# A change to a kernel

A Trainium2 kernel in raw Bass. Each change is traced through the code before it is run; then its result is given, and at the end why.

## The inputs

From the reference program:

~~~python
kernel_name = 'mk_macaron_d1_jaxref_r8_83ef56'
~~~

The reference program's inputs, by name, type and shape:

~~~text
L0_attn_x: float32 [8, 512, 128]
L0_attn_wq: float32 [128, 128]
L0_attn_bq: float32 [128]
L0_attn_wk: float32 [128, 128]
L0_attn_bk: float32 [128]
L0_attn_wv: float32 [128, 128]
L0_attn_bv: float32 [128]
L0_attn_wo: float32 [128, 128]
L0_attn_bo: float32 [128]
L0_attn_gamma: float32 [128]
L0_attn_beta: float32 [128]
L0_ffn_router_w: float32 [64, 128]
L0_ffn_w_gate: float32 [64, 128, 96]
L0_ffn_w_up: float32 [64, 128, 96]
L0_ffn_w_down: float32 [64, 96, 128]
L0_ffn_ws_gate_up: float32 [128, 192]
L0_ffn_ws_down: float32 [96, 128]
~~~

## The kernel

This version passes the check below. Parts that the changes do not touch are left out, as marked.

~~~python
from contextlib import ExitStack
import concourse.bass as bass
from concourse import mybir
F32 = mybir.dt.float32
BF16 = mybir.dt.bfloat16
U32 = mybir.dt.uint32
ALU = mybir.AluOpType
ACT = mybir.ActivationFunctionType
X = mybir.AxisListType.X
P = 128
def macaron_kernel(nc, x_in, wq, bq, wk, bk, wv, bv, wo, bo, gamma, beta,
                   router_w, w_gate, w_up, w_down, ws_gate_up, ws_down, out):
    B, S, D = x_in.shape
    T = B * S
    NT = T // P
    E, _, F = w_gate.shape
    K8, C = 8, 64
    NP2 = E // 2
    GT = 4
    NG = NT // GT
    NACC = 4
    ACC = T + C
    XW = D + E
    H, HD = 16, 8
    HS = S // H
    NH = P // HS
    NPART = 3
    NR = NPART * NPART * HD
    MR = P - 2
    SCALE = float(HD) ** -0.5
    LN_EPS = 1e-5
    NBUF = 4
    NPB = 8
    AW = 19072
    assert 2 * NACC == NPB and NH * HS == P and C * 2 == P and T % (P * GT) == 0
    x_rows = x_in.rearrange("b s d -> (b s) d")
    out_rows = out.rearrange("b s d -> (b s) d")
    xw_dram = [nc.dram_tensor(f"dispatch_rows{p}", [T, XW], F32, kind="Internal").ap() for p in range(2)]
    parts_dram = nc.dram_tensor("qk_parts", [4, 2 * NPART, P, P], BF16, kind="Internal").ap()
    ctx_dram = nc.dram_tensor("ctx", [4, P, 512], F32, kind="Internal").ap()
    acc_dram = [nc.dram_tensor(f"routed_sums{p}", [NACC * ACC, D], F32, kind="Internal").ap() for p in range(2)]
    with ExitStack() as ctx:
        def sb(name, shape, dt=F32):
            return ctx.enter_context(nc.sbuf_tensor(name, shape, dt))
        def sem(name):
            return ctx.enter_context(nc.semaphore(name))
        def wait(eng, s, value):
            if isinstance(s, Event):
                s, value = s.sem, value + s.base
            if isinstance(value, int) and value <= 0:
                return
            eng.wait_ge(s, value)
        def wait_each(eng, *waits):
            ready, taken = [], []
            for s, value in waits:
                if isinstance(s, Event):
                    s, value = s.sem, value + s.base
                if not isinstance(value, int):
                    count = eng.alloc_register()
                    eng.reg_mov(count, value)
                    taken.append(count)
                    value = count
                elif value <= 0:
                    continue
                ready.append((s, value))
            for s, value in ready:
                eng.wait_ge(s, value)
            for count in taken:
                eng.free_register(count)
        def wait_apart(eng, *waits):
            wait_each(eng, (s_cst, 1), *waits)
        x_sb = sb("x_sb", [P, NT, D])
        z_sb = sb("z_sb", [P, NT * D])
        xT_all = z_sb[:]
        wg_sb = sb("wg_sb", [P, E, F])
        wu_sb = sb("wu_sb", [P, E, F])
        wd_sb = sb("wd_sb", [F, E, D])
        wsgu_sb = sb("wsgu_sb", [P, 2 * F])
        wsd_sb = sb("wsd_sb", [F, D])
        rw_sb = sb("rw_sb", [E, D])
        rwT = sb("rwT", [P, E])
        ident = sb("ident", [P, P])
        identb = sb("identb", [P, P], BF16)
        zeros = sb("zeros", [P, 10 * D])
        keyt = sb("keyt", [P, NT])
        slot_c = sb("slot_c", [P, 1])
        acc_off = sb("acc_off", [P, NP2])
        stats = sb("stats", [P, NT, 6])
        mv = sb("mv", [P, NT, 2])
        rstd = sb("rstd", [P, NT])
        xn_sb = sb("xn_sb", [P, 2, GT, D])
        arena = sb("arena", [P, AW])
        used = [0]
        def carve(words, start=None):
            if start is not None:
                used[0] = start
            a = used[0]
            used[0] += words
            assert used[0] <= AW, used[0]
            return arena[:, a:a + words]
        xT_r = [carve(GT * P) for _ in range(2)]
        d_r = [carve(GT * E) for _ in range(2)]
        e_r = [carve(GT * E) for _ in range(2)]
        top_r = [carve(GT * K8) for _ in range(2)]
        w_r = [carve(GT * E) for _ in range(2)]
        m_r = [carve(GT) for _ in range(2)]
        den_r = [carve(GT) for _ in range(2)]
        key = carve(NT * E)
        KT = carve(NT * E)
        cand = carve(C)
        merged = carve(2 * C)
        slots = carve(C)
        kc = carve(NP2)
        tokf = carve(NP2)
        emp = carve(NP2)
        gidx = carve(NP2).bitcast(U32)
        sidx = carve(NP2).bitcast(U32)
        NGB = 16
        gat = [carve(XW) for _ in range(NGB)]
        gT = [carve(2 * P) for _ in range(2)]
        sil = [carve(4 * C) for _ in range(2)]
        hid = [carve(4 * C) for _ in range(2)]
        NYB = 4
        y_r = [carve(D) for _ in range(NYB)]
        shh = [carve(GT * P) for _ in range(2)]
        QC = H * P
        q_st = [carve(QC // 2, 0 if i == 0 else None).bitcast(BF16) for i in range(NBUF)]
        k_st = [carve(QC // 2).bitcast(BF16) for i in range(NBUF)]
        p_r = [carve(H * HS) for _ in range(NPB)]
        v_all = carve(NBUF * NH * 4 * 32)
        v_r = [v_all[:, i * NH * 128:(i + 1) * NH * 128].rearrange("p (g k c) -> p g k c", g=NH, k=4) for i in range(NBUF)]
        acc_r = p_r
        shs = [xT_r[0], xT_r[1]]
        shu = [acc_r[0], acc_r[1]]
        shy = [acc_r[2], acc_r[3]]
        xn_r = [carve(P) for _ in range(2)]
        xTt_r = [carve(P) for _ in range(2)]
        qk_r = [carve(2 * P) for _ in range(2)]
        res_r = [carve(2 * P) for _ in range(2)]
        part_r = [carve(3 * P).bitcast(BF16) for _ in range(2)]
        ctx_r = [carve(H * HS) for _ in range(2)]
        num_r = [carve(P) for _ in range(2)]
        den2_r = [carve(P) for _ in range(2)]
        cT_r = [carve(P) for _ in range(2)]
        mx_r = [carve(NH * 4) for _ in range(2)]
        mhl_r = [carve(NH * 4).bitcast(BF16) for _ in range(2)]
        mT_r = [carve(2 * P).bitcast(BF16)[0:8, :] for _ in range(2)]
        def heads(stack, rows, g):
            return stack[rows, :].rearrange("r (c g) -> r c g", g=NH)[:, :, g]
        wqk_raw = sb("wqk_raw", [P, 2 * D])
        wqk_sb = sb("wqk_sb", [P, 2 * D])
        wv_sb = sb("wv_sb", [P, D])
        wo_sb = sb("wo_sb", [P, D])
        bqk_sb = sb("bqk_sb", [P, 2])
        bv_sb = sb("bv_sb", [P, 32])
        bo_sb = sb("bo_sb", [P, D])
        gamma_sb = sb("gamma_sb", [P, D])
        beta_sb = sb("beta_sb", [P, D])
        statz = sb("statz", [P, NT, 6])
        mvz = sb("mvz", [P, NT, 2])
        rstdz = sb("rstdz", [P, NT])
        negm = sb("negm", [P, NT])
        psum = ctx.enter_context(nc.psum_tensor("psum", [P, 8 * 512], F32))
        bank = [psum[:, i * 512:(i + 1) * 512] for i in range(8)]
        s_x = [sem(f"x_loaded{c}") for c in range(4)]
        s_wr = sem("router_loaded")
        s_wsh = sem("shared_loaded")
        s_wexp = sem("experts_loaded")
        s_cst = sem("constants_ready")
        s_cst1 = sem("constants_step")
        s_zero = sem("zeros_ready")
        s_rwp = sem("router_transposed")
        s_rws = sem("router_copied")
        s_acc0 = [sem(f"sums_zeroed{p}") for p in range(2)]
        s_out = sem("out_stored")
        totals = dict(stats_done=NT, var_ready=NT, eps_added=1, std_ready=1, rstd_ready=1,
                      xn_ready=NG, xT_in_psum=NG, xT_copied=2 * NG, logits_in_psum=NG, row_max=NG, shifted_logits=NT,
                      top8_found=NT, top8_marked=NT, keys_ready=NG, exp_ready=NG, masked_exp=NG, exp_sum=NG,
                      exp_recip=NG, weights_ready=NG, keys_transposed=4, keys_copied=4, list_step=38,
                      slots_transposed=1, indices_ready=1, shared_up_in_psum=NG, shared_up_copied=NG, shared_silu=NG, shared_hidden=NG,
                      shared_out_in_psum=NG, shared_out_copied=NG, shared_added=NG, x_centered=NG, slotsT_in_psum=NP2 // 2, slotsT_copied=NP2 // 2,
                      gate_up_in_psum=NP2 // 2, silu_ready=NP2 // 2, hidden_ready=NP2 // 2, y_in_psum=NP2 // 2,
                      y_weighted=2 * NP2, sums_step=2 * NG, sums_paired=NG, sums_added=NG)
        for i in range(2):
            totals[f"xn_stored{i}"] = totals[f"weights_stored{i}"] = 16 * NG // 2
            totals[f"scattered{i}"] = 16 * NP2 // 2
            totals[f"sums_loaded{i}"] = 16 * NACC * NG // 2
        for i in range(NGB):
            totals[f"gathered{i}"] = 16 * NP2 // NGB
        ffn_sems = {name: sem(name) for name in totals}
        class Event:
            def __init__(self, name, p):
                self.sem, self.base = ffn_sems[name], p * totals[name]
        class Ffn:
            def __init__(self, p):
                n = lambda s: Event(s, p)
                self.p = p
                self.stat, self.aggr, self.sd, self.rs = n("stats_done"), n("var_ready"), n("std_ready"), n("rstd_ready")
                self.ve = n("eps_added")
                self.xn, self.xtp, self.xts = n("xn_ready"), n("xT_in_psum"), n("xT_copied")
                self.lg, self.mx, self.d = n("logits_in_psum"), n("row_max"), n("shifted_logits")
                self.top, self.rep, self.key = n("top8_found"), n("top8_marked"), n("keys_ready")
                self.ex, self.es, self.den = n("exp_ready"), n("masked_exp"), n("exp_sum")
                self.rden, self.w = n("exp_recip"), n("weights_ready")
                self.cen = n("x_centered")
                self.xns = [n(f"xn_stored{i}") for i in range(2)]
                self.ws = [n(f"weights_stored{i}") for i in range(2)]
                self.ktp, self.kts = n("keys_transposed"), n("keys_copied")
                self.rnd = n("list_step")
                self.slp = n("slots_transposed")
                self.idx = n("indices_ready")
                self.shp, self.shs, self.shh = n("shared_up_in_psum"), n("shared_silu"), n("shared_hidden")
                self.shc = n("shared_up_copied")
                self.sho, self.shy, self.shx = n("shared_out_in_psum"), n("shared_out_copied"), n("shared_added")
                self.gat = [n(f"gathered{i}") for i in range(NGB)]
                self.gtp, self.gts = n("slotsT_in_psum"), n("slotsT_copied")
                self.gu, self.sil, self.hid = n("gate_up_in_psum"), n("silu_ready"), n("hidden_ready")
                self.y, self.ys = n("y_in_psum"), n("y_weighted")
                self.sca = [n(f"scattered{i}") for i in range(2)]
                self.accl = [n(f"sums_loaded{i}") for i in range(2)]
                self.pair = n("sums_paired")
                self.add, self.acca = n("sums_step"), n("sums_added")
        ffns = [Ffn(0), Ffn(1)]
        s_watt = sem("att_weights_loaded")
        s_wqk = sem("wqk_permuted")
        s_vini = sem("v_ring_filled")
        s_kini = sem("k_stacks_filled")
        s_vst = sem("v_ring_step")
        a_xc = sem("a_x_centered")
        a_stat, a_aggr, a_ve, a_sd, a_rs = sem("a_stats"), sem("a_var"), sem("a_eps"), sem("a_std"), sem("a_rstd")
        a_xn = sem("a_xn_ready")
        a_zb = sem("a_residual_ready")
        a_xb = sem("a_x_plus_beta")
        a_use = sem("a_misc_written")
# ... lines 235 to 255 left out
        def use(kind, t):
            if isinstance(t, int):
                return where[kind, t]
            return 5 * t + (where[kind, 10] - 50)
        def lap(n, r, ring, per):
            return n * (per // ring) + (per - r * (per // ring))
        block = ctx.enter_context(nc.Block())
        @block.sync
        def _(sp):
            for c in range(4):
                part = slice(c * NT // 4, (c + 1) * NT // 4)
                sp.dma_start(x_sb[:, part, :], x_rows.rearrange("(i p) d -> p i d", p=P)[:, part, :]).then_inc(s_x[c], 16)
            sp.dma_start(rw_sb[:], router_w).then_inc(s_wr, 16)
            sp.dma_start(wsgu_sb[:], ws_gate_up).then_inc(s_wsh, 16)
            sp.dma_start(wsd_sb[:], ws_down).then_inc(s_wsh, 16)
            sp.wait_ge(s_zero, 1)
            def zero_sums(p, part=0, parts=1):
                z = acc_dram[p].rearrange("(c p r) d -> c p (r d)", p=P, r=10)
                for c in range(part, z.shape[0], parts):
                    sp.dma_start(z[c], zeros[:]).then_inc(s_acc0[p], 16)
            sp.dma_start(wv_sb[:], wv).then_inc(s_watt, 16)
            sp.dma_start(wo_sb[:], wo.rearrange("(j d) n -> d j n", d=HD)).then_inc(s_watt, 16)
            for i, (w, b) in enumerate(((wq, bq), (wk, bk))):
                sp.dma_start(wqk_raw[:, i * D:(i + 1) * D], w).then_inc(s_watt, 16)
                sp.dma_start(bqk_sb[:, i:i + 1], b.rearrange("(j d o) -> d j o", d=HD, o=1), allow_slow_non_contiguous=True).then_inc(s_watt, 16)
            for jj in range(4):
                sp.dma_start(bv_sb[jj * 32:(jj + 1) * 32, :].rearrange("p (k d) -> p k d", k=4),
                             bv.rearrange("(o k jj d) -> jj o k d", o=1, k=4, jj=4)[jj].to_broadcast([32, 4, HD]))\
                  .then_inc(s_watt, 16)
            for t, b in ((bo_sb, bo), (gamma_sb, gamma), (beta_sb, beta)):
                sp.dma_start(t[:], b.rearrange("(o c) -> o c", o=1).to_broadcast([P, D])).then_inc(s_watt, 16)
            zero_sums(0, 0, 3)
            def ffn(f):
                rows = xw_dram[f.p].rearrange("(i p) c -> p i c", p=P)
                def store(g, r):
                    wait(sp, f.xn, g + 1)
                    sp.dma_start(rows[:, bass.ds(g * GT, GT), 0:D], xn_sb[:, r, :, :]).then_inc(f.xns[r].sem, 16)
                def store_w(g, r):
                    wait(sp, f.w, g + 1)
                    sp.dma_start(rows[:, bass.ds(g * GT, GT), D:XW], w_r[r].rearrange("p (i e) -> p i e", i=GT))\
                      .then_inc(f.ws[r].sem, 16)
                store(0, 0)
                store(1, 1)
                store_w(0, 0)
                if f.p == 0:
                    zero_sums(0, 1, 3)
                with sp.Fori(1, NG // 2) as i:
                    for r in range(2):
                        store(2 * i + r, r)
                        store_w(2 * i + (r - 1), 1 - r)
                store_w(NG - 1, 1)
                if f.p == 0:
                    zero_sums(0, 2, 3)
                    for w, t in ((w_gate, wg_sb), (w_up, wu_sb), (w_down, wd_sb)):
                        sp.dma_start(t[:], w.rearrange("e k n -> k e n")).then_inc(s_wexp, 16)
                wait(sp, f.shx, NG)
                wait(sp, f.sca[0], 16 * (NP2 // 2))
                wait(sp, f.sca[1], 16 * (NP2 // 2))
                accs = acc_dram[f.p].rearrange("(a t) d -> a t d", a=NACC)[:, 0:T, :].rearrange("a (i p) d -> a p i d", p=P)
                def load(g, r):
                    wait(sp, f.acca, g - 1)
                    for a in range(NACC):
                        sp.dma_start(acc_r[r * NACC + a].rearrange("p (i d) -> p i d", i=GT),
                                     accs[a, :, bass.ds(g * GT, GT), :]).then_inc(f.accl[r].sem, 16)
                def store_out(g):
                    wait(sp, f.acca, g + 1)
                    sp.dma_start(out_rows.rearrange("(i p) d -> p i d", p=P)[:, bass.ds(g * GT, GT), :],
                                 x_sb[:, bass.ds(g * GT, GT), :]).then_inc(s_out, 16)
                load(0, 0)
                load(1, 1)
                with sp.Fori(1, NG // 2) as i:
                    for r in range(2):
                        load(2 * i + r, r)
                        if f.p == 1:
                            store_out(2 * i + (r - 2))
                if f.p == 1:
                    store_out(NG - 2)
                    store_out(NG - 1)
                    sp.wait_ge(s_out, 16 * NG)
            def attention():
                def max_rows(t, r):
                    sp.wait_ge(a_read, use("m", t) + 1)
                    sp.dma_start(q_st[r][MR:P, :].rearrange("h (q c) -> h q c", q=4), mT_r[r % 2])\
                      .then_inc(a_mrow[r], 16)
                def stack_store(t, r):
                    sp.wait_ge(a_parts, t + 1)
                    sp.dma_start(parts_dram[r].rearrange("c p t -> p c t"),
                                 part_r[r % 2].rearrange("p (c t) -> p c t", t=P)).then_inc(a_pst, 16)
                def stack_load(t, r):
                    wait_each(sp, (a_ST, 16 * (t - 3)), (a_pst, 16 * t + 16))
                    parts = parts_dram[r].rearrange("c p t -> c (p t)")
                    for a in range(NPART):
                        rows = slice(a * NPART * HD, (a + 1) * NPART * HD)
                        sp.dma_start(q_st[r][rows, :], parts[a:a + 1].to_broadcast([NPART, P * P])).then_inc(a_stk[r], 16)
                    sp.dma_start(k_st[r][0:NR, :], parts[NPART:2 * NPART].rearrange("(o c) x -> o (c x)", o=1)
                                 .to_broadcast([NPART, NPART * P * P])).then_inc(a_stk[r], 16)
                def ctx_store(t, r):
                    sp.wait_ge(a_cx, t + 1)
                    sp.dma_start(ctx_dram[r], ctx_r[r % 2]).then_inc(a_cst, 16)
                def ctx_load(t, r):
                    wait_each(sp, (a_use, use("o", t - 2) + 1 if not isinstance(t, int) or t >= 2 else 0),
                              (a_cst, 16 * t + 16))
                    for k, dst in enumerate((num_r, den2_r)):
                        src = ctx_dram[r].rearrange("(g x) c -> g (x c)", g=NH)[:, k * HD * 512:(k + 1) * HD * 512]
                        sp.dma_start(dst[r % 2].rearrange("p (g s) -> p g s", g=NH),
                                     src.rearrange("g (p s) -> p g s", s=HS)).then_inc(a_cd[r % 2], 16)
                sp.wait_ge(s_vini, 2)
                sp.wait_ge(s_kini, 1)
                for t in range(3):
                    stack_store(t, t)
                    stack_load(t, t)
                stack_store(3, 3)
                max_rows(0, 0)
                def step(n, r, end=NT):
                    mid = not isinstance(n, int)
                    if mid or n + 3 < end:
                        stack_load(n + 3, (r + 3) % NBUF)
                    if mid or n + 1 < end:
                        max_rows(n + 1, (r + 1) % NBUF)
                    if mid or n >= 1:
                        ctx_store(n - 1, (r - 1) % NBUF)
                    if mid or n + 4 < end:
                        stack_store(n + 4, r)
                    if mid or n >= 1:
                        ctx_load(n - 1, (r - 1) % NBUF)
                for n in range(NBUF):
                    step(n, n)
                    zero_sums(1, n, NBUF)
                with sp.Fori(1, NT // NBUF - 1) as i:
                    for r in range(NBUF):
                        step(NBUF * i + r, r)
                for n in range(NT - NBUF, NT):
                    step(n, n % NBUF)
                ctx_store(NT - 1, (NT - 1) % NBUF)
                ctx_load(NT - 1, (NT - 1) % NBUF)
            ffn(ffns[0])
            attention()
            ffn(ffns[1])
        @block.gpsimd
        def _(pool):
            pool.memset(zeros[:], 0.0).then_inc(s_zero, 1)
            pool.memset(ident[:], 0.0).then_inc(s_cst1, 1)
            pool.memset(identb[:], 0.0).then_inc(s_cst1, 1)
            pool.wait_ge(s_cst1, 2)
            for t in (ident, identb):
                pool.affine_select(out=t[:], in_=t[:], compare_op=ALU.not_equal, fill=1.0, base=0,
                                   pattern=[[-1, P]], channel_multiplier=1).then_inc(s_cst, 1)
            f32 = dict(allow_small_or_imprecise_dtypes=True)
            pool.iota(keyt[:], pattern=[[-P, NT]], base=T, channel_multiplier=-1, **f32).then_inc(s_cst, 1)
            for half in range(2):
                rows = slice(half * C, (half + 1) * C)
                pool.wait_ge(s_cst, 3 + 2 * half)
                pool.iota(slot_c[rows, :], pattern=[[0, 1]], base=0, channel_multiplier=1, **f32).then_inc(s_cst, 1)
                pool.iota(acc_off[rows, :], pattern=[[0, NP2 // 2], [2 * ACC, 2]], base=half * ACC,
                          channel_multiplier=0, **f32).then_inc(s_cst, 1)
            def ffn(f):
                def normalise(g, r):
                    xn = xn_sb[:, r, :, :]
                    wait(pool, f.xns[r], 16 * ((g - r) // 2) if isinstance(g, int) else 8 * (g - r))
                    wait(pool, f.xtp, g - 1)
                    pool.tensor_tensor(xn, x_sb[:, bass.ds(g * GT, GT), :],
                                       mv[:, bass.ds(g * GT, GT), 0:1].to_broadcast([P, GT, D]),
                                       ALU.subtract).then_inc(f.cen.sem, 1)
                    wait(pool, f.cen, g + 1)
                    pool.tensor_tensor(xn, xn, rstd[:, bass.ds(g * GT, GT)].unsqueeze(2).to_broadcast([P, GT, D]),
                                       ALU.mult).then_inc(f.xn.sem, 1)
                pool.wait_ge(s_cst, 7)
                wait(pool, f.rs, 1)
                normalise(0, 0)
                normalise(1, 1)
                with pool.Fori(1, NG // 2) as i:
                    for r in range(2):
                        normalise(2 * i + r, r)
                def shared_mul(g, r):
                    wait(pool, f.shx, g - 1)
                    wait(pool, f.shs, g + 1)
                    wait(pool, f.shc, g + 1)
                    wait(pool, f.sho, g - 1)
                    pool.tensor_tensor(shh[r][0:F, :], shs[r][0:F, :], shu[r][0:F, :], ALU.mult).then_inc(f.shh.sem, 1)
                def shared_add(g, r):
                    wait(pool, f.shh, g + 2 if not isinstance(g, int) or g + 2 < NG else NG)
                    wait(pool, f.shy, g + 1)
                    xs = x_sb[:, bass.ds(g * GT, GT), :]
                    pool.tensor_tensor(xs, xs, shy[r].rearrange("p (i d) -> p i d", i=GT), ALU.add).then_inc(f.shx.sem, 1)
                shared_mul(0, 0)
                shared_mul(1, 1)
                shared_add(0, 0)
                with pool.Fori(1, NG // 2) as i:
                    for r in range(2):
                        shared_mul(2 * i + r, r)
                        shared_add(2 * i + (r - 1), 1 - r)
                shared_add(NG - 1, 1)
                wait(pool, f.shx, NG)
                wait(pool, f.idx, 1)
                for r in range(2):
                    wait(pool, f.xns[r], 16 * (NG // 2))
                    wait(pool, f.ws[r], 16 * (NG // 2))
                pool.wait_ge(s_acc0[f.p], 16 * (NACC * ACC // (P * 10)))
                def gather(k):
                    wait(pool, f.ys, 4 * ((k - NGB) // 2 + 1) if k >= NGB else 0)
                    pool.indirect_dma_start(out=gat[k % NGB], out_offset=None, in_=xw_dram[f.p],
                                            in_offset=bass.IndirectOffsetOnAxis(ap=gidx[:, k:k + 1], axis=0),
                                            ).then_inc(f.gat[k % NGB].sem, 16)
                LEAD = 12
                for k in range(LEAD):
                    gather(k)
                for k in range(NP2):
                    if k + LEAD < NP2:
                        gather(k + LEAD)
                    wait(pool, f.ys, 4 * (k // 2) + 2 * (k % 2) + 2)
                    wait(pool, f.sca[k % 2], 16 * (k // 2))
                    pool.indirect_dma_start(out=acc_dram[f.p], in_=y_r[k % NYB], in_offset=None,
                                            out_offset=bass.IndirectOffsetOnAxis(ap=sidx[:, k:k + 1], axis=0),
                                            compute_op=ALU.add).then_inc(f.sca[k % 2].sem, 16)
                def pair(g, r):
                    wait(pool, f.accl[r], 16 * NACC * ((g - r) // 2 + 1) if isinstance(g, int)
                                 else 8 * NACC * (g - r) + 16 * NACC)
                    a, b = acc_r[r * NACC + NACC - 2], acc_r[r * NACC + NACC - 1]
                    pool.tensor_tensor(a, a, b, ALU.add).then_inc(f.pair.sem, 1)
                if f.p == 1:
                    with pool.Fori(0, NG // 2) as i:
# ... lines 477 to 487 left out
            def clear_stacks():
                wait(pool, ffns[0].ys, 2 * NP2)
                for i in range(NBUF):
                    ins = pool.memset(q_st[i][:, :], 0.0)
                ins.then_inc(s_vini, 1)
                pool.memset(v_all, 0.0).then_inc(s_vst, 1)
                pool.wait_ge(s_vst, 1)
                pool.memset(v_all.rearrange("p (a c) -> p a c", c=32)[:, :, HD:2 * HD], 1.0).then_inc(s_vini, 1)
                pool.wait_ge(s_vini, 2)
            def center(t, r):
                xt = x_sb[:, bass.ds(t, 1), :].rearrange("p a d -> p (a d)")
                wait(pool, a_rs, 1 if isinstance(t, int) else 0)
                wait(pool, a_use, use("x", t - 2) + 1 if not isinstance(t, int) or t >= 2 else 0)
                pool.tensor_tensor(xn_r[r % 2], xt, mv[:, bass.ds(t, 1), 0].to_broadcast([P, D]), ALU.subtract)\
                    .then_inc(a_xc, 1)
                pool.wait_ge(a_xc, t + 1)
                pool.tensor_tensor(xn_r[r % 2], xn_r[r % 2], rstd[:, bass.ds(t, 1)].to_broadcast([P, D]), ALU.mult)\
                    .then_inc(a_xn, 1)
                pool.wait_ge(a_xn, t + 1)
                pool.tensor_tensor(z_sb[:, bass.ds(t * P, P)], xn_r[r % 2], bo_sb[:], ALU.add).then_inc(a_zb, 1)
                pool.tensor_tensor(xt, xt, beta_sb[:], ALU.add).then_inc(a_xb, 1)
            def split(t, r):
                p1, p2, p3 = [part_r[r % 2].rearrange("p (qk c t) -> p c qk t", qk=2, c=3)[:, c] for c in range(3)]
# ... lines 511 to 523 left out
                def prep(t, r):
                    center(t, r)
                    split(t, r)
# ... lines 527 to 541 left out
        def _(dve):
            def variance(first, last, stat, aggr, ve):
                inc = lambda ins, s: ins.then_inc(s.sem if isinstance(s, Event) else s, 1)
                for i in range(first, last):
                    wait(dve, stat, i + 1)
                    inc(dve.bn_aggr(mv[:, i, :], stats[:, i, :]), aggr)
                wait(dve, aggr, last)
                inc(dve.tensor_scalar(rstd[:, first:last], mv[:, first:last, 1], LN_EPS, None, ALU.add), ve)
            def inverse_std(first, last, count, sd, rs):
                wait(dve, sd, count)
                dve.reciprocal(rstd[:, first:last], rstd[:, first:last])\
                   .then_inc(rs.sem if isinstance(rs, Event) else rs, 1)
                wait(dve, rs, count)
            def v_copy(t, r):
                dve.wait_ge(a_use, use("v", t) + 1)
                wait(dve, a_PV, 4 * (t - 3))
                b = bv_sb[:].rearrange("p (k c) -> p k c", k=4).unsqueeze(1).to_broadcast([P, NH, 4, HD])
                dve.tensor_tensor(v_r[r][:, :, :, 0:HD], bank[7][:, 0:P].rearrange("p (g k c) -> p g k c", g=NH, k=4),
                                  b, ALU.add).then_inc(a_read, 1)
            def ffn(f):
                variance(0, NT, f.stat, f.aggr, f.ve)
                inverse_std(0, NT, 1, f.sd, f.rs)
                def route(g, r):
# ... lines 565 to 570 left out
                    dve.tensor_reduce(m_r[r], lg, X, ALU.max).then_inc(f.mx.sem, 1)
                    wait(dve, f.mx, g + 1)
                    for j in range(GT):
                        dve.tensor_scalar(d[:, j, :], lg[:, j, :], m_r[r][:, j:j + 1], -88.0,
                                          ALU.subtract, ALU.max).then_inc(f.d.sem, 1)
                    for j in range(GT):
                        wait_apart(dve, (f.d, g * GT + j + 1))
                        dve.max(top[:, j, :], d[:, j, :]).then_inc(f.top.sem, 1)
                    for j in range(GT):
                        wait_apart(dve, (f.top, g * GT + j + 1), (f.ex, g + 1))
                        dve.match_replace(d[:, j, :], top[:, j, :], d[:, j, :], 1.0).then_inc(f.rep.sem, 1)
                    wait(dve, f.rep, GT * (g + 1))
                    dve.scalar_tensor_tensor(out=kk[:, bass.ds(g * GT, GT), :], in0=d, scalar=0.5,
                                             in1=keyt[:, bass.ds(g * GT, GT)].unsqueeze(2).to_broadcast([P, GT, E]),
                                             op0=ALU.is_gt, op1=ALU.mult).then_inc(f.key.sem, 1)
                    dve.scalar_tensor_tensor(out=e_r[r], in0=d_r[r], scalar=0.5, in1=e_r[r],
                                             op0=ALU.is_gt, op1=ALU.mult).then_inc(f.es.sem, 1)
                    wait(dve, f.es, g + 1)
                    dve.tensor_reduce(den_r[r], e, X, ALU.add).then_inc(f.den.sem, 1)
                    wait(dve, f.den, g + 1)
                    dve.reciprocal(den_r[r], den_r[r]).then_inc(f.rden.sem, 1)
                    wait(dve, f.rden, g + 1)
                    wait(dve, f.ws[r], 16 * ((g - r) // 2) if isinstance(g, int) else 8 * (g - r))
                    dve.scalar_tensor_tensor(out=w_r[r].rearrange("p (j e) -> p j e", j=GT), in0=e, scalar=0.5,
                                             in1=den_r[r].unsqueeze(2).to_broadcast([P, GT, E]),
                                             op0=ALU.mult, op1=ALU.mult).then_inc(f.w.sem, 1)
                dve.wait_ge(s_cst, 7)
                route(0, 0)
                route(1, 1)
                with dve.Fori(1, NG // 2) as i:
                    for r in range(2):
                        route(2 * i + r, r)
                step = [0]
                def link(ins):
                    step[0] += 1
                    ins.then_inc(f.rnd.sem, 1)
                    wait(dve, f.rnd, step[0])
                def top_list(dst, src):
                    for c in range(0, C, 8):
                        link(dve.max(dst[:, c:c + 8], src))
                        if c + 8 < C:
                            link(dve.match_replace(src, dst[:, c:c + 8], src, 0.0))
                wait(dve, f.kts, 4)
                top_list(cand, KT)
                link(dve.tensor_copy(merged[0:E, 0:C], cand[0:E, :]))
                link(dve.tensor_copy(merged[0:E, C:2 * C], cand[E:2 * E, :]))
                top_list(slots[0:E, :], merged[0:E, :])
                wait(dve, f.slp, 1)
                both = bank[6][0:C, 0:E].rearrange("c (k two) -> c k two", two=2)
                link(dve.tensor_copy(kc[0:C, :], both[:, :, 0]))
                link(dve.tensor_copy(kc[C:P, :], both[:, :, 1]))
                link(dve.tensor_scalar(tokf, kc, -1.0, float(T), ALU.mult, ALU.add))
                link(dve.tensor_scalar(gidx, tokf, float(T - 1), None, ALU.min))
                link(dve.tensor_scalar(emp, kc, 0.0, slot_c[:, 0:1], ALU.is_equal, ALU.mult))
                link(dve.tensor_tensor(emp, emp, acc_off[:], ALU.add))
                dve.tensor_tensor(sidx, tokf, emp, ALU.add).then_inc(f.idx.sem, 1)
                def hidden(q):
                    r = q % 2
                    wait(dve, f.sil, q + 1)
                    wait(dve, f.y, q - 1)
                    dve.tensor_tensor(hid[r][0:F, :], sil[r][0:F, :], bank[2 + r][0:F, 4 * C:8 * C],
                                      ALU.mult).then_inc(f.hid.sem, 1)
                hidden(0)
                for q in range(NP2 // 2):
                    r = q % 2
                    if q + 1 < NP2 // 2:
                        hidden(q + 1)
                    wait(dve, f.y, q + 1)
                    for j in range(2):
                        k = 2 * q + j
                        wait(dve, f.sca[k % 2], 16 * ((k - NYB) // 2 + 1) if k >= NYB else 0)
                        for half in range(2):
                            rows = slice(half * C, (half + 1) * C)
                            col = D + 2 * k + half
                            dve.tensor_scalar(y_r[k % NYB][rows, :], bank[4 + r][rows, j * D:(j + 1) * D],
                                              gat[k % NGB][rows, col:col + 1], None, ALU.mult).then_inc(f.ys.sem, 1)
                def add(g, r):
                    xs = x_sb[:, bass.ds(g * GT, GT), :]
                    for a in range(NACC - 1):
                        if a == 0:
                            wait(dve, f.accl[r], 16 * NACC * ((g - r) // 2 + 1) if isinstance(g, int)
                                        else 8 * NACC * (g - r) + 16 * NACC)
                        else:
                            wait(dve, f.add, 2 * g + a)
                        if a == NACC - 2:
                            wait(dve, f.pair, g + 1)
                        src = acc_r[r * NACC + a].rearrange("p (i d) -> p i d", i=GT)
                        ins = dve.tensor_tensor(xs, xs, src, ALU.add)
                        ins.then_inc((f.add if a < NACC - 2 else f.acca).sem, 1)
                def next_stats(g):
                    wait(dve, f.acca, g + 1)
                    for j in range(GT):
                        dve.bn_stats(stats[:, bass.ds(g * GT + j, 1), :].rearrange("p a c -> p (a c)"),
                                     x_sb[:, bass.ds(g * GT + j, 1), :].rearrange("p a d -> p (a d)")).then_inc(a_stat, 1)
                if f.p == 1:
                    with dve.Fori(0, NG // 2) as i:
                        for r in range(2):
                            add(2 * i + r, r)
                    return
                for i in range(NBUF):
                    if i == 2:
                        wait(dve, f.sca[0], 16 * (NP2 // 2))
                        wait(dve, f.sca[1], 16 * (NP2 // 2))
                    ins = dve.memset(k_st[i][:, :], -1.0)
                ins.then_inc(s_kini, 1)
                dve.wait_ge(s_watt, 16 * 13)
                for i in range(2):
                    dve.tensor_copy(wqk_sb[:, i * D:(i + 1) * D].rearrange("k (d j) -> k d j", d=HD),
                                    wqk_raw[:, i * D:(i + 1) * D].rearrange("k (j d) -> k d j", d=HD)).then_inc(s_wqk, 1)
                for g in range(NG):
                    add(g, g % 2)
                    next_stats(g)
                    if g == 0:
# ... lines 684 to 690 left out
            def attention():
                variance(GT, NT, a_stat, a_aggr, a_ve)
                inverse_std(GT, NT, 2, a_sd, a_rs)
                def row_max(t, r, p):
                    dve.wait_ge(a_S, 8 * t + (p + 1))
                    src = psum[:, (p % 2) * 1024:(p % 2) * 1024 + 1024].rearrange("p (a k) -> p a k", a=2)
                    dve.tensor_reduce(mx_r[r % 2][:, 2 * p:2 * p + 2], src, X, ALU.max).then_inc(a_mx, 1)
                def max_high(t, r):
                    dve.wait_ge(a_mx, 8 * t + 8)
                    hl = mhl_r[r % 2].rearrange("p (g h q) -> p g h q", g=NH, h=2)
                    mx = mx_r[r % 2].rearrange("p (g q) -> p g q", g=NH)
                    dve.tensor_copy(hl[:, :, 0, :], mx).then_inc(a_hi, 1)
                def max_low(t, r):
                    dve.wait_ge(a_hi, t + 1)
                    hl = mhl_r[r % 2].rearrange("p (g h q) -> p g h q", g=NH, h=2)
                    mx = mx_r[r % 2].rearrange("p (g q) -> p g q", g=NH)
                    dve.tensor_tensor(hl[:, :, 1, :], mx, hl[:, :, 0, :], ALU.subtract).then_inc(a_hl, 1)
                def ctx_div(t, r):
                    dve.wait_ge(a_cd[r % 2], lap(t, r % 2, 2, 16 * 2))
                    dve.reciprocal(den2_r[r % 2], den2_r[r % 2]).then_inc(a_rc, 1)
                    dve.wait_ge(a_rc, t + 1)
                    wait(dve, a_use, use("o", t - 2) + 1 if not isinstance(t, int) or t >= 2 else 0)
                    dve.tensor_tensor(cT_r[r % 2], num_r[r % 2], den2_r[r % 2], ALU.mult).then_inc(a_ct, 1)
                def z_add(t):
                    dve.wait_ge(a_use, use("o", t) + 1)
                    dve.wait_ge(a_zb, t + 1)
                    z = z_sb[:, bass.ds(t * P, P)]
                    dve.tensor_tensor(z, bank[7][:, 0:P], z, ALU.add).then_inc(a_read, 1)
                def z_stats(t):
                    dve.wait_ge(a_read, use("o", t) + 1)
                    dve.bn_stats(statz[:, bass.ds(t, 1), :].rearrange("p a c -> p (a c)"),
                                 z_sb[:, bass.ds(t * P, P)]).then_inc(a_zs, 1)
# ... lines 723 to 761 left out
                dve.wait_ge(a_za, NT)
                dve.tensor_scalar(rstdz[:], mvz[:, :, 1], LN_EPS, None, ALU.add).then_inc(a_zve, 1)
                dve.wait_ge(a_zsd, 1)
                dve.reciprocal(rstdz[:], rstdz[:]).then_inc(a_zrs, 1)
# ... lines 766 to 769 left out
                for g in range(NG):
                    z = z_sb[:, g * GT * P:(g + 1) * GT * P].rearrange("p (i d) -> p i d", i=GT)
                    xs = x_sb[:, g * GT:(g + 1) * GT, :]
                    dve.wait_ge(a_fin1, g + 1)
                    dve.tensor_tensor(xs, xs, z, ALU.add).then_inc(a_fin, 1)
                    dve.wait_ge(a_fin, g + 1)
                    for t in range(g * GT, (g + 1) * GT):
# ... lines 777 to 787 left out
        def _(act):
            def ffn(f):
                wait(act, f.ve, 1)
                act.activation(rstd[:], rstd[:], ACT.Sqrt).then_inc(f.sd.sem, 1)
                def route(g, r):
                    wait(act, f.xtp, g + 1)
                    wait(act, f.lg, g - 1)
                    act.activation(xT_r[r], bank[r][:], ACT.Copy).then_inc(f.xts.sem, 1)
                    act.activation(xT_all[:, bass.ds(g * (GT * P), GT * P)], bank[r][:], ACT.Copy).then_inc(f.xts.sem, 1)
                    wait(act, f.d, GT * (g + 1))
                    wait(act, f.w, g - 1)
                    act.activation(e_r[r], d_r[r], ACT.Exp).then_inc(f.ex.sem, 1)
                route(0, 0)
                route(1, 1)
                with act.Fori(1, NG // 2) as i:
                    for r in range(2):
                        route(2 * i + r, r)
                for b in range(4):
                    wait(act, f.ktp, b + 1)
                    act.activation(KT[:, b * 512:(b + 1) * 512], bank[4 + b][:], ACT.Copy).then_inc(f.kts.sem, 1)
                def shared_up(g, r):
                    wait(act, f.shp, g + 1)
                    wait(act, f.shh, g - 1)
                    act.activation(shs[r][0:F, :], bank[r][0:F, :], ACT.Silu).then_inc(f.shs.sem, 1)
                    act.activation(shu[r][0:F, :], bank[2 + r][0:F, :], ACT.Copy).then_inc(f.shc.sem, 1)
                def shared_out(g, r):
                    wait(act, f.sho, g + 1)
                    wait(act, f.shx, g - 1)
                    act.activation(shy[r], bank[4 + r][:], ACT.Copy, scale=0.5).then_inc(f.shy.sem, 1)
                shared_up(0, 0)
                shared_up(1, 1)
                shared_out(0, 0)
                with act.Fori(1, NG // 2) as i:
                    for r in range(2):
                        shared_up(2 * i + r, r)
                        shared_out(2 * i + (r - 1), 1 - r)
                shared_out(NG - 1, 1)
                for q in range(NP2 // 2):
                    r = q % 2
                    wait(act, f.gtp, q + 1)
                    wait(act, f.gu, q - 1)
                    act.activation(gT[r], bank[r][:, 0:2 * P], ACT.Copy).then_inc(f.gts.sem, 1)
                    wait(act, f.gu, q + 1)
                    wait(act, f.hid, q - 1)
                    act.activation(sil[r][0:F, :], bank[2 + r][0:F, 0:4 * C], ACT.Silu).then_inc(f.sil.sem, 1)
            def attention():
                def std(first, last, count):
                    act.wait_ge(a_ve, count)
                    act.activation(rstd[:, first:last], rstd[:, first:last], ACT.Sqrt).then_inc(a_sd, 1)
                std(0, GT, 1)
                def xT_copy(t, r):
                    act.wait_ge(a_use, use("x", t) + 1)
                    act.activation(xTt_r[r % 2], bank[7][:, 0:P], ACT.Copy).then_inc(a_read, 1)
                def qk_copy(t, r):
                    act.wait_ge(a_use, use("q", t) + 1)
                    wait(act, a_parts, t - 1)
                    for i in range(2):
                        ins = act.activation(qk_r[r % 2][:, i * P:(i + 1) * P].rearrange("p (s g) -> p g s", g=NH),
                                             bank[7][:, i * P:(i + 1) * P].rearrange("p (g s) -> p g s", g=NH),
                                             ACT.Identity, bias=bqk_sb[:, i:i + 1])
                    ins.then_inc(a_read, 1)
                def max_copy(t, r):
                    act.wait_ge(a_use, use("m", t) + 1)
                    if not isinstance(t, int) or t >= 2:
                        act.wait_ge(a_mrow[(r - 2) % NBUF], lap(t - 2, (r - 2) % NBUF, NBUF, 16))
                    act.activation(mT_r[r % 2].rearrange("m (c g) -> m g c", g=NH),
                                   bank[7][0:8, 0:2 * P].bitcast(BF16).rearrange("m (g c) -> m g c", g=NH),
                                   ACT.Copy).then_inc(a_read, 1)
                def ctx_copy(t, r):
                    act.wait_ge(a_PV, 4 * t + 4)
                    if not isinstance(t, int) or t >= 2:
                        act.wait_ge(a_cd[r % 2], lap(t - 2, r % 2, 2, 16 * 2))
                    act.activation(ctx_r[r % 2], bank[6][:, :], ACT.Copy).then_inc(a_cx, 1)
# ... lines 861 to 900 left out
        def _(pe):
            def ffn(f):
                def route(g, r):
                    wait(pe, f.xn, g + 1)
                    wait(pe, f.xts, 2 * (g - 1))
                    for j in range(GT):
                        ins = pe.transpose(bank[r][:, j * P:(j + 1) * P], xn_sb[:, r, j, :], ident[:])
                    ins.then_inc(f.xtp.sem, 1)
                    wait(pe, f.xts, 2 * g + 1)
                    wait(pe, f.d, GT * (g - 1))
                    for j in range(GT):
                        ins = pe.matmul(bank[2 + r][:, j * E:(j + 1) * E], xT_r[r][:, j * P:(j + 1) * P], rwT[:],
                                        start=True, stop=True)
                    ins.then_inc(f.lg.sem, 1)
# ... lines 915 to 926 left out
                def up(g, r):
                    wait(pe, f.shc, g - 1)
                    pe.matmul(bank[r][0:F, :], wsgu_sb[:, 0:F], xT_all[:, bass.ds(g * (GT * P), GT * P)],
                              start=True, stop=True)
                    pe.matmul(bank[2 + r][0:F, :], wsgu_sb[:, F:2 * F], xT_all[:, bass.ds(g * (GT * P), GT * P)],
                              start=True, stop=True).then_inc(f.shp.sem, 1)
                def down(g, r):
                    wait(pe, f.shh, g + 1)
                    wait(pe, f.shy, g - 1)
                    for j in range(GT):
                        ins = pe.matmul(bank[4 + r][:, j * D:(j + 1) * D], shh[r][0:F, j * P:(j + 1) * P], wsd_sb[:],
                                        start=True, stop=True)
                    ins.then_inc(f.sho.sem, 1)
# ... lines 940 to 953 left out
                def slots_t(q):
                    r = q % 2
                    wait(pe, f.gts, q - 1)
                    for j in range(2):
                        k = 2 * q + j
                        wait(pe, f.gat[k % NGB], 16 * (k // NGB + 1))
                        ins = pe.transpose(bank[r][:, j * P:(j + 1) * P], gat[k % NGB][:, 0:D], ident[:])
                    ins.then_inc(f.gtp.sem, 1)
                def down_e(q):
# ... lines 963 to 965 left out
                    for j in range(2):
                        for half in range(2):
                            e = 4 * q + 2 * j + half
                            rows = slice(half * C, (half + 1) * C)
                            ins = pe.matmul(bank[4 + r][rows, j * D:(j + 1) * D],
                                            hid[r][0:F, (2 * j + half) * C:(2 * j + half + 1) * C], wd_sb[:, e, :],
                                            start=True, stop=True)
# ... lines 973 to 975 left out
                slots_t(0)
                for q in range(NP2 // 2):
                    r = q % 2
                    wait(pe, f.gts, q + 1)
# ... lines 980 to 984 left out
                    ins.then_inc(f.gu.sem, 1)
                    if q + 1 < NP2 // 2:
                        slots_t(q + 1)
                    if q:
                        down_e(q - 1)
                down_e(NP2 // 2 - 1)
            pe.wait_ge(s_cst, 2)
            pe.wait_ge(s_wr, 16)
            pe.transpose(bank[0][:, 0:E], rw_sb[:], ident[0:E, 0:E]).then_inc(s_rwp, 1)
            pe.wait_ge(s_rws, 1)
            def attention():
                def misc(kind, t):
                    i = use(kind, t)
                    wait(pe, a_read, i)
                def xT(t, r):
                    pe.wait_ge(a_xn, t + 1)
                    misc("x", t)
                    pe.transpose(bank[7][:, 0:P], xn_r[r % 2], ident[:]).then_inc(a_use, 1)
                def qk(t, r):
                    misc("q", t)
                    for i in range(2):
                        ins = pe.matmul(bank[7][:, i * P:(i + 1) * P], wqk_sb[:, i * D:(i + 1) * D], xTt_r[r % 2],
                                        start=True, stop=True)
                    ins.then_inc(a_use, 1)
                def v(t, r):
                    misc("v", t)
                    for g in range(NH):
                        for jj in range(4):
                            ins = pe.matmul(bank[7][jj * 32:(jj + 1) * 32, g * 32:(g + 1) * 32],
                                            xTt_r[r % 2][:, g * HS:(g + 1) * HS],
                                            wv_sb[:].rearrange("e (k jj d) -> e jj k d", k=4, jj=4)[:, jj, :, :],
                                            start=True, stop=True, tile_position=(0, jj * 32))
                    ins.then_inc(a_use, 1)
                def maxT(t, r):
                    pe.wait_ge(a_hl, t + 1)
                    misc("m", t)
                    for g in range(NH):
                        ins = pe.transpose(bank[7][0:8, g * P // 2:(g + 1) * P // 2].bitcast(BF16),
                                           mhl_r[r % 2][:, 8 * g:8 * g + 8], identb[:])
                    ins.then_inc(a_use, 1)
                def proj(t, r):
                    pe.wait_ge(a_ct, t + 1)
                    misc("o", t)
                    pe.matmul(bank[7][:, 0:D], cT_r[r % 2], wo_sb[:], start=True, stop=True).then_inc(a_use, 1)
                def scores(t, r, tau):
                    g, qt = tau // 4, tau % 4
                    if tau == 0:
                        pe.wait_ge(a_stk[r], lap(t, r, NBUF, 16 * (NPART + 1)))
                    if tau % 2 == 0:
                        wait(pe, a_mx, 8 * t + (tau // 2 - 1))
                    rows = slice(0, MR)
                    ins = pe.matmul(bank[tau % 4][:, :], heads(q_st[r], rows, g)[:, qt * P:(qt + 1) * P],
                                    heads(k_st[r], rows, g), start=True, stop=True)
                    if tau % 2:
                        ins.then_inc(a_S, 1)
                def scores_t(t, r, tau):
                    kt, g = tau // 4, tau % 4
                    if tau == 0:
                        pe.wait_ge(a_mrow[r], lap(t, r, NBUF, 16))
                    wait(pe, a_P, 16 * t + (tau - 1))
                    rows = slice(0, P)
                    keys = heads(k_st[r], rows, g)[:, kt * P:(kt + 1) * P]
                    pe.matmul(bank[4 + tau % 2][:, :], keys, heads(q_st[r], rows, g), start=True, stop=True)\
                      .then_inc(a_ST, 1)
                def pv(t, r, kt):
                    pe.wait_ge(a_P, 16 * t + (4 * kt + 4))
                    if kt == 0:
                        wait(pe, a_cx, t)
                        pe.wait_ge(a_read, use("v", t) + 1)
                    for g in range(NH):
                        ins = pe.matmul(bank[6][32 * g:32 * g + 32, :], v_r[r][:, g, kt, :], p_r[(4 * kt + g) % NPB],
                                        start=(kt == 0), stop=(kt == 3), tile_position=(0, 32 * g))
                    ins.then_inc(a_PV, 1)
# ... lines 1058 to 1078 left out
                pe.wait_ge(s_wqk, 2)
                wait(pe, ffns[0].ys, 2 * NP2)
                def prep(t):
                    xT(t, t)
                    qk(t, t)
                    if t < 3:
                        v(t, t)
# ... lines 1086 to 1107 left out
_INS = ["L0_attn_x", "L0_attn_wq", "L0_attn_bq", "L0_attn_wk", "L0_attn_bk", "L0_attn_wv", "L0_attn_bv", "L0_attn_wo",
        "L0_attn_bo", "L0_attn_gamma", "L0_attn_beta", "L0_ffn_router_w", "L0_ffn_w_gate", "L0_ffn_w_up",
        "L0_ffn_w_down", "L0_ffn_ws_gate_up", "L0_ffn_ws_down"]
def kernel(**inputs):
# ... lines 1112 to 1116 left out
    for name in _INS:
        a = np.ascontiguousarray(inputs[name])
        arrays[f"in_{name}"] = a
        args.append(nc.dram_tensor(f"in_{name}", a.shape, mybir.dt.from_np(a.dtype), kind="ExternalInput").ap())
    out = nc.dram_tensor("out_x", inputs["L0_attn_x"].shape, F32, kind="ExternalOutput").ap()
# ... lines 1122 to 1125 left out
~~~

## The check

Each version is built for the chip and then run in the instruction-level simulator with its race detector on. The run must end, and the outputs must be finite and agree with the reference within bounds. A version can fail by a data race, a semaphore race, a deadlock, NaN or inf, wrong values, a read of memory that it has not written, or a refusal by the build. The simulator fills memory that was never written with NaN and refuses most reads of bytes that still belong to an earlier tile.

## Change 1, to the kernel above

~~~diff
--- before.py
+++ after.py
@@ -115,6 +115,9 @@
         emp = carve(NP2)
         gidx = carve(NP2).bitcast(U32)
         sidx = carve(NP2).bitcast(U32)
+        row_p = carve(NP2).bitcast(U32)
+        row_i = carve(NP2).bitcast(U32)
+        rowf = carve(NP2)
         NGB = 16
         gat = [carve(XW) for _ in range(NGB)]
         gT = [carve(2 * P) for _ in range(2)]
@@ -176,7 +179,7 @@
         totals = dict(stats_done=NT, var_ready=NT, eps_added=1, std_ready=1, rstd_ready=1,
                       xn_ready=NG, xT_in_psum=NG, xT_copied=2 * NG, logits_in_psum=NG, row_max=NG, shifted_logits=NT,
                       top8_found=NT, top8_marked=NT, keys_ready=NG, exp_ready=NG, masked_exp=NG, exp_sum=NG,
-                      exp_recip=NG, weights_ready=NG, keys_transposed=4, keys_copied=4, list_step=38,
+                      exp_recip=NG, weights_ready=NG, keys_transposed=4, keys_copied=4, list_step=41,
                       slots_transposed=1, indices_ready=1, shared_up_in_psum=NG, shared_up_copied=NG, shared_silu=NG, shared_hidden=NG,
                       shared_out_in_psum=NG, shared_out_copied=NG, shared_added=NG, x_centered=NG, slotsT_in_psum=NP2 // 2, slotsT_copied=NP2 // 2,
                       gate_up_in_psum=NP2 // 2, silu_ready=NP2 // 2, hidden_ready=NP2 // 2, y_in_psum=NP2 // 2,
@@ -311,7 +314,7 @@
                 wait(sp, f.shx, NG)
                 wait(sp, f.sca[0], 16 * (NP2 // 2))
                 wait(sp, f.sca[1], 16 * (NP2 // 2))
-                accs = acc_dram[f.p].rearrange("(a t) d -> a t d", a=NACC)[:, 0:T, :].rearrange("a (i p) d -> a p i d", p=P)
+                accs = acc_dram[f.p].rearrange("(a t) d -> a t d", a=NACC)[:, 0:T, :].rearrange("a (p i) d -> a p i d", p=P)
                 def load(g, r):
                     wait(sp, f.acca, g - 1)
                     for a in range(NACC):
@@ -405,7 +408,7 @@
             for half in range(2):
                 rows = slice(half * C, (half + 1) * C)
                 pool.wait_ge(s_cst, 3 + 2 * half)
-                pool.iota(slot_c[rows, :], pattern=[[0, 1]], base=0, channel_multiplier=1, **f32).then_inc(s_cst, 1)
+                pool.iota(slot_c[rows, :], pattern=[[0, 1]], base=1, channel_multiplier=1, **f32).then_inc(s_cst, 1)
                 pool.iota(acc_off[rows, :], pattern=[[0, NP2 // 2], [2 * ACC, 2]], base=half * ACC,
                           channel_multiplier=0, **f32).then_inc(s_cst, 1)
             def ffn(f):
@@ -623,7 +626,10 @@
                 link(dve.tensor_scalar(gidx, tokf, float(T - 1), None, ALU.min))
                 link(dve.tensor_scalar(emp, kc, 0.0, slot_c[:, 0:1], ALU.is_equal, ALU.mult))
                 link(dve.tensor_tensor(emp, emp, acc_off[:], ALU.add))
-                dve.tensor_tensor(sidx, tokf, emp, ALU.add).then_inc(f.idx.sem, 1)
+                link(dve.tensor_scalar(row_p, gidx, P - 1, NT.bit_length() - 1, ALU.bitwise_and, ALU.logical_shift_left))
+                link(dve.tensor_scalar(row_i, gidx, P.bit_length() - 1, None, ALU.logical_shift_right))
+                link(dve.tensor_tensor(rowf, row_p, row_i, ALU.add))
+                dve.tensor_tensor(sidx, rowf, emp, ALU.add).then_inc(f.idx.sem, 1)
                 def hidden(q):
                     r = q % 2
                     wait(dve, f.sil, q + 1)
~~~

### Trace

1. The hunks in order.
 - Carves: `row_p`, `row_i`, `rowf`, NP2 words each, between `sidx` and `gat`. Every later carve of the FFN layout moves up.
 - `list_step` goes from 38 to 41.
 - `accs` view: `(i p)` becomes `(p i)`, so the row for (p, i) is p*NT+i.
 - `slot_c` iota base goes from 0 to 1.
 - Index code: three linked DVE instructions compute `rowf`, and `sidx = rowf + emp`.

2. Sizes. `merged[0:E]` from `cand[E:2 * E]` gives E = 64. KT is four blocks of 512 words, so NT*E = 2048 and NT = 32, T = 4096, NP2 = 32, NG = 8. ACC = 4160. `zero_sums` covers 4*4160 = 16640 rows = 13*1280, which agrees.

3. Index arithmetic. `keyt` holds T - (128 i + p), so `tokf` is the token number, or 4096 for an empty slot, and `gidx` caps that at 4095. Token 0 gives row 0. Token 129 (p=1, i=1) gives (1<<5)+1 = 33 = p*NT+i. Token 4095 gives 127*32+31 = 4095. `accs` now reads row p*NT+i into partition p, group position i, and `x_sb` holds token i*128+p there, so both sides agree.

4. Do empty slots stay in the spare rows? `gidx` = 4095 gives row 4095, `emp` = slot+1+acc_off, so the target is 4096..4159 plus the offset, below ACC = 4160. The base change of `slot_c` closes this. The gather still uses `gidx` on `xw_dram`, whose `(i p)` layout is unchanged.

5. Semaphore count. `top_list` makes 8+7 = 15 links, twice 30; two copies 32; two `kc` copies 34; `tokf`, `gidx`, `emp`, `emp` make 38; three more make 41. `totals` says 41, so the base of the second pass is right. Each link waits for its own step, so every new read follows its write.

6. Operands. The AND and shifts act on U32 SBUF tensors on VectorE with integer immediates. The Trainium skill's page on DVE scalar operands says bit-vector mode passes raw bits and an immediate is a raw pattern. How the builder encodes a Python integer is not printed; integers are the natural form. The add of two U32 values below 4096 is exact in fp32. All operands start at partition 0, so the quadrant rule raises nothing.

7. Space. FFN layout in words: the two `xT_r` 1024, `d_r` 1536, `e_r` 2048, `top_r` 2112, `w_r` 2624, `m_r` and `den_r` 2640, `key` 4688, KT 6736, `cand` 6800, `merged` 6928, `slots` 6992. Then `kc` to `sidx` end at 7152 and the new three at 7248. `gat` 7248..10320, `gT` to 10832, `sil` to 11344, `hid` to 11856, `y_r` to 12368, `shh` to 13392. The attention layout restarts at 0 and ends near 19008 of 19072, unchanged. No assert fires.

8. Overlaps between the layouts do change. Attention: `q_st` 0..4096, `k_st` 4096..8192, `p_r` 8192..12288, `v_all` 12288..14336. New rows 7152..7248 lie in `k_st[2]` and `k_st[3]`; the DVE clears those only after `if i == 2:` waits on both `f.sca`. That closes the indices.

9. `gat[15]` now reaches 10320 and enters `acc_r[4]`. Can a sums load overwrite it? SP waits `f.sca[0]` and `f.sca[1]` at 256 before `load(0, 0)`; the last scatter waits `f.ys` at 64, so all `gat` reads by DVE are done. `shu` and `shy` share words with `gat`, but gathers wait `f.shx` at NG. Both close.

10. `shh` moves to 12368..13392, inside `v_all`. The pool memset follows `wait(pool, f.shx, NG)`, which follows `shy` and `sho`, so the PE reads are over. In the second pass the `shh` writes follow PE work issued after `pv`; matmuls complete in program order. Closed.

11. `y_r`: before, `y_r[3]` was 12144..12272, 16 words below `v_all`. Now it is 12240..12368, so words 12288..12368 belong to `v_all` too. Who writes them next in pass 0? `clear_stacks` does `pool.memset(v_all, 0.0)`. Its only printed guard is `wait(pool, ffns[0].ys, 2 * NP2)`, meaning the weighted rows are written by DVE, not that they were read. The reader is the scatter of k = 31 (31 % 4 = 3), a DMA signalling `f.sca[1]`.

12. Does queue order help? The scatter is issued by the same pool queue before the memset, but the Trainium skill's DMA page says the ordering a kernel author has is the completion semaphore. The loop waits `f.sca[1]` at 16*15 before issuing k = 31, so k = 31 itself is not waited on there. The `q_st` memsets in front only take time; they order nothing.

13. What could still order it is a pool wait downstream of `sca`: `pair` waits `f.accl`, which SP raises only after both `sca` reach 256. If the pass-0 pairs all precede `clear_stacks`, the memset is ordered. The call site and the pass-0 pair code are left out (the missing part of `ffn` and the lines after `split`), so this is not settled. The printed guard on `ys` alone was sufficient under the old layout, since `y_r` then ended at 12272; under the new one it no longer covers the bytes the memset writes.

14. Weighing. Row mapping, spare rows, counts, space and the other moved overlaps hold. The one access whose printed guard does not reach is the `v_all` memset against the scatter reading `y_r[3]`, with the unseen order of pairs and `clear_stacks` deciding it. The forecast leans to a data race between the pool memset and that DMA; a pass stays quite possible if pairs come first.

Verdict before the run: it fails with a data race (chance of passing: 43 in 100).

### Result

The version failed with a data race.

~~~text
RaceCondition: Single-core race (core 0)
WRITE(arena) without proper synchronization with prior op READ(arena) that updates scattered1 to 256, but this WRITE only waited on scattered1 >= 240. The prior op is SDMA packets on SWDGE queue 0 (qPoolDynamic) engines 0,1,2,3,4,5,6,7,8,9,10,11,12,13,14,15 (#63 on engine 0).
Prior Instruction I-1137 :  PL DMACopy out=[dt.float32@routed_sums0_set:[[128, 16640], [1, 128]]] in=[dt.float32@arena_set+12240:[[19072, 128], [1, 128]], dt.uint32@arena_set+7151:[[19072, 128], [1, 1]], R[Pool_last_index_1135]] queue=qPoolDynamic mode=Copy oob_is_err=True cce_op=AluOpType.add single_packet=False ant_dge_precooked=False  update:S[scattered1]+=16
Current Instruction I-1143 :  PL Memset out=[dt.float32@arena_set+12288:[[19072, 128], [1, 2048]]] mode=Const constant=0  update:S[v_ring_step]++1
~~~

## Trying a fix

Step 11 found it: the READ is scatter k = 31 taking `y_r[3]` at 12240, the WRITE the `v_all` memset from 12288. `scattered1` needs 256; 240 was waited. `clear_stacks` must wait for that completion, which keeps the layout; `y_r[3]` scatters all use `sca[1]`.

~~~diff
--- before.py
+++ after.py
@@ -494,4 +494,5 @@
                     ins = pool.memset(q_st[i][:, :], 0.0)
                 ins.then_inc(s_vini, 1)
+                wait(pool, ffns[0].sca[1], 16 * (NP2 // 2))
                 pool.memset(v_all, 0.0).then_inc(s_vst, 1)
                 pool.wait_ge(s_vst, 1)
~~~

A count of 256 on `scattered1` means every odd scatter of the first pass has landed, so the memset follows all reads of `y_r[3]`. Those scatters are issued earlier on the same engine and need nothing later from it, so no deadlock should arise. No space or semaphore total changes. The remaining risk is a second overlap or wrong index values hidden by the early stop; the traced mapping makes both unlikely. Chance of passing: 88 in 100.

The patched version passed the check.

The run confirms the missing completion wait and shows no second fault in the simulator; the patched version was not run on a chip. The patch cures the fault and keeps the whole change. It gives up the overlap of the last scatter that reads `y_r[3]` with the `v_all` memset; the `q_st` memsets stay ahead of the wait. Carving the three new rows after `shh` would also move `y_r[3]` back below `v_all`; untested.

## Why change 1 failed

The deciding rule is on the Trainium skill's DMA page: of a DMA's completion count, only the full value shows that the DMA has finished. A count that its source was written says nothing of its read. Before the change the layout protected the same lines, since the two buffers shared no words. A chip is exposed too, since nothing keeps the zeros from reaching rows the scatter still has to add; not run there.

The trace in hindsight. Steps 11 and 12 decided it: the shared words, the guard on `ys` alone, and the completion that was not waited for. The layout sums in steps 7 and 11 also agree with the arena offsets in the message. Step 13 left the order of the pass-0 pairs and `clear_stacks` open because the call site and the pair code for that pass are left out; the result settles that no such wait ordered the memset. Step 6 rested on how the builder takes integer immediates; the patched version builds and passes with the same AND, shifts and add, so that doubt closes for the simulator.

To carry over. When a buffer is carved into an arena that two phases lay out separately, recompute the range of every later buffer against the other phase's ranges, and for each new overlap check that the next writer is ordered, directly or through other waits, after the earlier uses of those words have completed, which for a DMA means its full count.
